# A change to a kernel

A Trainium2 kernel in Tile for eight cores. Each change is traced through the code before it is run; then its result is given, and at the end why.

## The reference

~~~python
import numpy as np
import jax
import jax.numpy as jnp
def _softmax(x, axis=-1):
    return jax.nn.softmax(x, axis=axis)
def _gelu(x):
    return jax.nn.gelu(x, approximate=True)
def _silu(x):
    return jax.nn.silu(x)
def _sigmoid(x):
    return jax.nn.sigmoid(x)
def _layernorm(x, axis=-1, eps=1e-05):
    m = jnp.mean(x, axis=axis, keepdims=True)
    v = jnp.var(x, axis=axis, keepdims=True)
    return (x - m) / jnp.sqrt(v + eps)
def _scatter_add(tgt, idx, src, axis=0):
    return tgt.at[idx].add(src)
def _segment_sum(src, seg, n):
    return jax.ops.segment_sum(src, seg, n)
kernel_name = 'mk_early_fusion_d1_tok_img256_r4_fdeaf4'
def setup_float32(seed: int=0):
    np.random.seed(seed)
    _w = jnp.asarray
    def _rec_inputs():
        import jax
        import jax.numpy as jnp
        _rk = jax.random.key(0)
        x = -7.10856e-05 + 0.999911 * jax.random.normal(jax.random.fold_in(_rk, 1), (8, 64, 128, 64), jnp.float32)
        txt = -0.000161634 + 0.479995 * jax.random.normal(jax.random.fold_in(_rk, 2), (8, 32, 64), jnp.float32)
        return (x, txt)
    x, txt = _rec_inputs()
    def _L0_tok_setup():
        import jax, jax.numpy as jnp
        import numpy as np
        PATCH_LEN = 16
        STRIDE = 8
        PAD = 8
        key = jax.random.key(0)
        k1, k2 = jax.random.split(key)
        x = jax.random.normal(k1, (32, 64, 128, 64), dtype=jnp.float32)
        in_feat = 64 * (PATCH_LEN // 2 + 1) * 2
        W = jax.random.normal(k2, (64, in_feat), dtype=jnp.float32) * 0.02
        return {'x': x, 'W': W}
    _L0_tok_all = _L0_tok_setup()
    _L0_tok_in = {k: v for k, v in _L0_tok_all.items() if k in ('W',)}
    del _L0_tok_all
    def _L0_attn_setup():
        import jax, jax.numpy as jnp
        import numpy as np
        DIM = 64
        NUM_HEADS = 4
        HEAD_DIM = DIM // NUM_HEADS
        SCALE = HEAD_DIM ** (-0.5)
        key = jax.random.key(0)
        k1, k2, k3, k4 = jax.random.split(key, 4)
        B, N, C = (2, 1024, DIM)
        x = jax.random.normal(k1, (B, N, C), dtype=jnp.float32)
        w_qkv = jax.random.normal(k2, (3 * C, C), dtype=jnp.float32) * C ** (-0.5)
        w_proj = jax.random.normal(k3, (C, C), dtype=jnp.float32) * C ** (-0.5)
        b_proj = jax.random.normal(k4, (C,), dtype=jnp.float32) * 0.02
        return {'x': x, 'w_qkv': w_qkv, 'w_proj': w_proj, 'b_proj': b_proj}
    _L0_attn_all = _L0_attn_setup()
    _L0_attn_in = {k: v for k, v in _L0_attn_all.items() if k in ('w_qkv', 'w_proj', 'b_proj')}
    del _L0_attn_all
    def _L0_ffn_setup():
        import jax, jax.numpy as jnp
        import numpy as np
        B, T, D, H, E = (16, 1024, 64, 128, 8)
        key = jax.random.key(0)
        ks = jax.random.split(key, 5)
        x = jax.random.normal(ks[0], (B, T, D), dtype=jnp.float32)
        gate_w = jax.random.normal(ks[1], (D, E), dtype=jnp.float32) * 0.02
        gate_b = jnp.zeros((E,), dtype=jnp.float32)
        W1 = jax.random.normal(ks[2], (E, D, H), dtype=jnp.float32) * 0.02
        b1 = jnp.zeros((E, H), dtype=jnp.float32)
        W2 = jax.random.normal(ks[3], (E, H, D), dtype=jnp.float32) * 0.02
        b2 = jnp.zeros((E, D), dtype=jnp.float32)
        return {'x': x, 'gate_w': gate_w, 'gate_b': gate_b, 'W1': W1, 'b1': b1, 'W2': W2, 'b2': b2}
    _L0_ffn_all = _L0_ffn_setup()
    _L0_ffn_in = {k: v for k, v in _L0_ffn_all.items() if k in ('gate_w', 'gate_b', 'W1', 'b1', 'W2', 'b2')}
    del _L0_ffn_all
    return {'x': x, 'txt': txt, 'L0_tok_W': _L0_tok_in['W'], 'L0_attn_w_qkv': _L0_attn_in['w_qkv'], 'L0_attn_w_proj': _L0_attn_in['w_proj'], 'L0_attn_b_proj': _L0_attn_in['b_proj'], 'L0_ffn_gate_w': _L0_ffn_in['gate_w'], 'L0_ffn_gate_b': _L0_ffn_in['gate_b'], 'L0_ffn_W1': _L0_ffn_in['W1'], 'L0_ffn_b1': _L0_ffn_in['b1'], 'L0_ffn_W2': _L0_ffn_in['W2'], 'L0_ffn_b2': _L0_ffn_in['b2']}
def reference_float32(x, txt, L0_tok_W, L0_attn_w_qkv, L0_attn_w_proj, L0_attn_b_proj, L0_ffn_gate_w, L0_ffn_gate_b, L0_ffn_W1, L0_ffn_b1, L0_ffn_W2, L0_ffn_b2):
    import jax
    import jax.numpy as jnp
    def _L0_tok_ref(x, W):
        import jax, jax.numpy as jnp
        import numpy as np
        PATCH_LEN = 16
        STRIDE = 8
        PAD = 8
        B, C, T, V = x.shape
        xp = jnp.pad(x, ((0, 0), (0, 0), (0, PAD), (0, 0)), mode='edge')
        Tp = T + PAD
        N = (Tp - PATCH_LEN) // STRIDE + 1
        idx = jnp.arange(N)[:, None] * STRIDE + jnp.arange(PATCH_LEN)[None, :]
        patches = xp[:, :, idx, :]
        patches = jnp.transpose(patches, (0, 4, 2, 3, 1))
        xf = jnp.fft.rfft(patches, axis=-2, norm='ortho')
        F = xf.shape[-2]
        x_real = xf.real.reshape(B, V, N, F * C)
        x_imag = xf.imag.reshape(B, V, N, F * C)
        x_emb = jnp.concatenate([x_real, x_imag], axis=-1)
        x_emb = x_emb @ W.T
        return x_emb.reshape(B, V * N, -1)
    def _L0_attn_ref(x, w_qkv, w_proj, b_proj):
        import jax, jax.numpy as jnp
        import numpy as np
        DIM = 64
        NUM_HEADS = 4
        HEAD_DIM = DIM // NUM_HEADS
        SCALE = HEAD_DIM ** (-0.5)
        B, N, C = x.shape
        H, D = (NUM_HEADS, HEAD_DIM)
        qkv = x @ w_qkv.T
        qkv = qkv.reshape(B, N, 3, H, D).transpose(2, 0, 3, 1, 4)
        q, k, v = (qkv[0], qkv[1], qkv[2])
        attn = jnp.einsum('bhnd,bhmd->bhnm', q, k) * SCALE
        attn = jax.nn.softmax(attn, axis=-1)
        out = jnp.einsum('bhnm,bhmd->bhnd', attn, v)
        out = out.transpose(0, 2, 1, 3).reshape(B, N, C)
        out = out @ w_proj.T + b_proj
        return out
    def _L0_ffn_ref(x, gate_w, gate_b, W1, b1, W2, b2):
        import jax, jax.numpy as jnp
        import numpy as np
        B, T, D, H, E = (16, 1024, 64, 128, 8)
        Bb, Tt, Dd = x.shape
        Ee = gate_w.shape[1]
        xf = x.reshape(-1, Dd)
        N = xf.shape[0]
        logits = xf @ gate_w + gate_b
        probs = jax.nn.softmax(logits, axis=-1)
        top2_vals, top2_idx = jax.lax.top_k(probs, 2)
        cw = jnp.zeros((N, Ee), dtype=xf.dtype).at[jnp.arange(N)[:, None], top2_idx].add(top2_vals)
        def step(acc, params):
            w1, bb1, w2, bb2, we = params
            h = jax.nn.gelu(xf @ w1 + bb1, approximate=False)
            y = h @ w2 + bb2
            return (acc + we[:, None] * y, None)
        out, _ = jax.lax.scan(step, jnp.zeros_like(xf), (W1, b1, W2, b2, cw.T))
        return out.reshape(Bb, Tt, Dd)
    h = _L0_tok_ref(x, L0_tok_W)
    h = jnp.concatenate([h, txt], axis=1)
    h = h + _L0_attn_ref(_layernorm(h, axis=-1), L0_attn_w_qkv, L0_attn_w_proj, L0_attn_b_proj)
    h = h + _L0_ffn_ref(_layernorm(h, axis=-1), L0_ffn_gate_w, L0_ffn_gate_b, L0_ffn_W1, L0_ffn_b1, L0_ffn_W2, L0_ffn_b2)
    return h
_drawn_inputs = setup_float32
def setup_float32(seed=0):
    import zlib
    import numpy as np
    out = dict(_drawn_inputs(seed))
    spreads = {'L0_ffn_gate_b': (0.0, 0.1), 'L0_ffn_b1': (0.0, 0.8), 'L0_ffn_b2': (0.0, 0.1)}
    factors = {'L0_ffn_W1': 7.059, 'L0_ffn_W2': 6.027}
    for name, (base, spread) in spreads.items():
        noise = np.random.default_rng([zlib.crc32(name.encode()), seed]).standard_normal(out[name].shape)
        drawn = base * np.exp(spread * noise) if base else spread * noise
        out[name] = jnp.asarray(drawn.astype(out[name].dtype))
    for name, factor in factors.items():
        out[name] = (out[name] * factor).astype(out[name].dtype)
    return out
def setup_inputs():
    return {k: jnp.asarray(v).astype(jnp.bfloat16) for k, v in setup_float32(0).items()}
def reference(**inputs):
    out = reference_float32(**{k: v.astype(jnp.float32) for k, v in inputs.items()})
    return jax.tree.map(lambda v: v.astype(jnp.bfloat16), out)
~~~

## The kernel

This version passes the check below. Parts that the changes do not touch are left out, as marked.

~~~python
import numpy as np
import concourse.bass as bass
import concourse.tile as tile
from concourse import mybir
F32 = mybir.dt.float32
F16 = mybir.dt.float16
BF16 = mybir.dt.bfloat16
I32 = mybir.dt.int32
ALU = mybir.AluOpType
ACTF = mybir.ActivationFunctionType
AX = mybir.AxisListType
ENG = mybir.EngineType
SAFE = (74.0 / 64.0) ** 2
SHIFT = 0.125
def input_shard_spec():
    m = ("core_a", "core_b", "hbm")
    return {"x": (m, None, None, None), "txt": (m, None, None)}
def kernel(tc, ins, outs):
    nc = tc.nc
    x, txt = ins["x"], ins["txt"]
    out = outs[0]
    p = np.arange(16)[None, :]
# ... lines 23 to 41 left out
    ):
        eps = cp.tile([128, 1], F32, name="eps")
        nc.vector.memset(eps[:], 1e-5)
        warm = cp.tile([128, 1], F32, name="warm")
        nc.scalar.activation(warm[:], eps[:], ACTF.Sqrt)
        dft = cp.tile([18, 16], F16, name="dft")
        nc.sync.dma_start(out=dft[:], in_=c_dft[:, :])
        wf = cp.tile([18, 64, 64], BF16, name="wf")
        nc.sync.dma_start(out=wf[:], in_=ins["L0_tok_W"][:, :].rearrange("d (r c) -> r d c", r=18))
        wqkv = cp.tile([64, 3, 64], BF16, name="wqkv")
        tx = cp.tile([32, 64], BF16, name="tx")
        nc.gpsimd.dma_start(out=tx[:], in_=txt[0])
        xs = cp.tile([128, 17, 4, 64], BF16, name="xs")
        xv = x[0].rearrange("c (n h j) v -> h c n (j v)", n=16, h=2, j=4)
        xsf = xs[:].rearrange("p n j v -> p n (j v)")
        cst = cp.tile([128, 324], F16, name="cst")
# ... lines 58 to 67 left out
        w1r = cp.tile([65, 1032], BF16, name="w1r")
# ... lines 69 to 72 left out
        wpn = cp.tile([64, 64], BF16, name="wpn")
        nc.sync.dma_start(out=wpn[:], in_=ins["L0_attn_w_proj"][:, :])
        wpa = cp.tile([65, 64], BF16, name="wpa")
        nc.sync.dma_start(out=wpa[64:65, :], in_=ins["L0_attn_b_proj"][:].unsqueeze(0))
        w2 = cp.tile([128, 8, 64], BF16, name="w2")
        nc.sync.dma_start(out=w2[:], in_=ins["L0_ffn_W2"][:, :, :].rearrange("e k m -> k e m"))
        b2 = cp.tile([8, 64], BF16, name="b2")
        nc.sync.dma_start(out=b2[:], in_=ins["L0_ffn_b2"][:, :])
        wqT = cp.tile([64, 4, 32], BF16, name="wqT")
        wkT = cp.tile([64, 4, 32], BF16, name="wkT")
        nc.vector.memset(wqT[:], 0.0)
        nc.vector.memset(wkT[:], 0.0)
        vbd = cp.tile([128, 4, 17], F16, name="vbd")
        nc.vector.memset(vbd[:], 0.0)
        kbd = cp.tile([128, 4, 32], BF16, name="kbd")
        nc.vector.memset(kbd[:], 0.0)
        qbd = cp.tile([128, 4, 32], BF16, name="qbd")
        nc.vector.memset(qbd[:], 0.0)
        nmx = cp.tile([128, 1056], BF16, name="nmx")
        nc.vector.memset(nmx[:], 0.0)
        kone = cp.tile([128, 1], F32, name="kone")
# ... lines 94 to 96 left out
        qm = cp.tile([128, 4, 1024], BF16, name="qm")
        nc.vector.memset(qm[:], 0.0)
        va = cp.tile([128, 8, 4, 17], F16, name="va")
# ... lines 100 to 102 left out
        wvT = cp.tile([64, 64], BF16, name="wvT")
        for h in range(2):
            nc.gpsimd.tensor_copy(xs[64 * h:64 * h + 64, 16], xs[64:128, 15, 3:4, :].to_broadcast([64, 4, 64]))
        oT = cp.tile([65, 1056], F16, name="oT")
        identb = cp.tile([128, 128], BF16, name="identb")
        x2T = cp.tile([128, 1056], F16, name="x2T")
        w1c = cp.tile([128, 8, 128], F16, name="w1c")
        gwc = cp.tile([64, 8], F16, name="gwc")
        hnT = cp.tile([64, 1056], F16, name="hnT")
        q_sb = cp.tile([128, 1024], BF16, name="q_sb")
        k_sb = cp.tile([128, 1024], BF16, name="k_sb")
        h_sb = cp.tile([128, 9, 64], F32, name="h_sb")
        h1 = cp.tile([128, 9, 64], F32, name="h1")
        obs = {
            0: cp.tile([128, 5, 64], BF16, name="ob0"),
            2: cp.tile([128, 2, 64], BF16, name="ob2"),
            3: cp.tile([128, 2, 64], BF16, name="ob3"),
        }
        wz = cp.tile([128, 512], BF16, name="wz")
        nc.gpsimd.memset(wz[:], 0.0)
        def warm_up(d, n):
            for _ in range(n):
                nc.tensor.matmul(d, lhsT=wz[:, 0:128], rhs=wz[:], start=True, stop=True)
        def keep_warm(n, tag):
            d = misc([128, 512], F32, "kw" + tag)
            warm_up(d[:], n)
        def misc(shape, dt, name):
            return pm.tile(shape, dt, tag="m", name=name)
        def wt_pool(shape, dt, name):
            return po.tile(shape, dt, tag="o", name=name)
        side = []
        def chain(*ops):
            for op in ops:
                op()
                if side:
                    side.pop(0)()
        def stats(src, n, tag, mv=None):
            P = src.shape[0]
            st = wk.tile([128, 4, 6], F32, name="st" + tag, tag="st")
            if mv is None:
                mv = wk.tile([128, 4, 2], F32, name="mv" + tag, tag="mv", bufs=4)
            chain(*[lambda i=i: nc.vector.bn_stats(st[:P, i, :], src[:, i, :]) for i in range(n)])
            chain(*[lambda i=i: nc.vector.bn_aggr(mv[:P, i, :], st[:P, i, :]) for i in range(n)])
            return mv
        def rstd_sqrt(mv, P, n, tag):
            v = wk.tile([128, 5], F32, name="v" + tag, tag="v")
            nc.scalar.activation(v[:P, :n], mv[:P, :n, 1], ACTF.Sqrt, bias=eps[:P])
            return v
        def rstd_recip(v, P, n, tag):
            y = wk.tile([128, 5], F32, name="y" + tag, tag="y", bufs=4)
            nc.vector.reciprocal(y[:P, :n], v[:P, :n])
            return y
        def rstd_act(mv, P, n, tag):
            return rstd_recip(rstd_sqrt(mv, P, n, tag), P, n, tag)
        def rstd_start(mv, P, n, tag):
            v = wk.tile([128, 5], F32, name="v" + tag, tag="v")
            y = wk.tile([128, 5], F32, name="y" + tag, tag="y", bufs=4)
            t = wk.tile([128, 5], F32, name="t" + tag, tag="t")
            ti = wk.tile([128, 5], I32, name="ti" + tag, tag="ti")
            chain(
                lambda: nc.vector.tensor_scalar(v[:P, :n], mv[:P, :n, 1], 1e-5, None, op0=ALU.add),
                lambda: nc.vector.tensor_scalar(ti[:P, :n], v[:P, :n].bitcast(I32), 1, None, op0=ALU.logical_shift_right),
                lambda: nc.vector.tensor_scalar(y[:P, :n].bitcast(I32), ti[:P, :n], -1.0, float(0x5F3759DF), op0=ALU.mult, op1=ALU.add),
            )
            return y, v, t
        def rstd_step(yvt, P, n):
            y, v, t = yvt
            chain(
                lambda: nc.vector.tensor_tensor(t[:P, :n], y[:P, :n], y[:P, :n], op=ALU.mult),
                lambda: nc.vector.scalar_tensor_tensor(t[:P, :n], t[:P, :n], -0.5, v[:P, :n], op0=ALU.mult, op1=ALU.mult),
                lambda: nc.vector.scalar_tensor_tensor(y[:P, :n], t[:P, :n], 1.5, y[:P, :n], op0=ALU.add, op1=ALU.mult),
            )
        def rstd_dve(mv, P, n, tag):
            yvt = rstd_start(mv, P, n, tag)
            rstd_step(yvt, P, n)
            rstd_step(yvt, P, n)
            return yvt[0]
        def apply(src, dst, mv, y, i0, n, pool_from=None):
            P = src.shape[0]
            for i in range(n):
                d, sr = dst[:, i], src[:, i, :]
                if len(d.shape) == 3:
                    sr = sr.unsqueeze(1).to_broadcast([P, 2, 64])
                eng = nc.gpsimd if pool_from is not None and i >= pool_from else nc.vector
                eng.tensor_scalar(d, sr, mv[:P, i0 + i, 0:1], y[:P, i0 + i:i0 + i + 1], op0=ALU.subtract, op1=ALU.mult)
        def transposes(src, n, tag, pool=None):
            P = src.shape[0]
            tp = (pool or misc)([64, 512], F16, "tp" + tag)
            for i in range(n):
                nc.tensor.transpose(tp[:, i * P:(i + 1) * P], src[:, i, :], ident[0:P, 0:P])
            return tp
        M = cp.tile([128, 2, 2, 2, 4, 16], F16, name="M")
        Mv = M[:].rearrange("p g t b j d -> p b j g d t")
        wd = cp.tile([64, 2, 64], BF16, name="wd")
        gr = wt_pool([64, 2, 64], F32, "gr")
        for g in range(2):
# ... lines 199 to 202 left out
            if g == 1:
                nc.vector.tensor_copy(identb[:], ident)
                wt = ps.tile([64, 4, 64], BF16, tag="s", name="wt")
# ... lines 206 to 224 left out
        hself = cp.tile([64, 4], F32, name="hself")
# ... lines 226 to 228 left out
        mv01 = wk.tile([128, 4, 2], F32, name="mvf01", tag="mv", bufs=4)
        hnt = wk.tile([32, 1, 64], F16, name="hnt", tag="hnt")
        def tokens(tiles, hp, t0=0):
            for t, i in enumerate(tiles, t0):
                k = 0
                for b in range(2):
                    for j in range(4):
                        for a in range(2):
                            n = 4 * a + i if i < 4 else 8 + 4 * ((i - 4) // 2) + 2 * a + i % 2
                            nc.tensor.matmul(hp[64 * a:64 * a + 64, t, :], lhsT=xs[:, n + b, j, :], rhs=Mv[:, b, j], start=(k == 0), stop=(k == 7))
                        k += 1
# ... lines 240 to 243 left out
        gk = cp.tile([64, 64], F32, name="gk")
        nc.vector.tensor_tensor(gk[:], gr[:, 1, :], hmask, op=ALU.mult)
        nc.vector.tensor_tensor(gk[:], gr[:, 0, :], gk[:], op=ALU.mult)
        rs = cp.tile([64, 1], F32, name="rs")
# ... lines 248 to 254 left out
        tpk = ps.tile([128, 2, 512], F32, tag="s", name="tpk")
# ... lines 256 to 261 left out
        fm = cp.tile([1, 1], F32, name="fm")
        nc.vector.tensor_reduce(fm[:], fs[:], axis=AX.X, op=ALU.max)
        flag = cp.tile([1, 1], I32, name="flag")
# ... lines 265 to 270 left out
        hn01 = wk.tile([128, 4, 64], F16, name="hn01", tag="hn")
# ... lines 272 to 274 left out
        def front_T(c, hn):
            tp = transposes(hn, 2, f"f{c}")
            nc.vector.tensor_copy(hnT[:, 256 * c:256 * c + 256], tp[:, 0:256])
        def front_qk(c):
            cols = slice(256 * c, 256 * c + 256)
            kp = misc([128, 256], F32, f"kp{c}")
            qp = ps.tile([128, 256], F32, tag="s", name="qp0") if c == 0 else misc([128, 256], F32, f"qp{c}")
            nc.tensor.matmul(kp[:], lhsT=wk2, rhs=hnT[:, cols], start=True, stop=True)
            nc.tensor.matmul(qp[:], lhsT=wq2, rhs=hnT[:, cols], start=True, stop=True)
            return kp, qp
        def front_k(c, kq):
            cols = slice(256 * c, 256 * c + 256)
            if c == 0:
                nc.scalar.activation(k_sb[:, cols], kq[0][:], ACTF.Identity, bias=kone[:])
            else:
                nc.vector.tensor_scalar(k_sb[:, cols], kq[0][:], kone[:], None, op0=ALU.add)
        def front_q(c, kq):
            cols = slice(256 * c, 256 * c + 256)
            if c == 0:
                nc.vector.tensor_copy(q_sb[:, cols], kq[1][:])
            else:
                nc.vector.tensor_tensor(q_sb[:, cols], kq[1][:], nmx[:, cols], op=ALU.add)
            eng = nc.vector if c < 2 else nc.gpsimd
            for h in range(4):
                r = slice(32 * h, 32 * h + 32)
                eng.tensor_copy(qm[r, h, cols], q_sb[r, cols])
        tpx = [ps.tile([64, 512], F16, tag="s", name="tpx0")[:], tpk[0:64, 0, :].bitcast(F16)]
# ... lines 302 to 317 left out
        def row_maxima():
            def sm(shape, dt, name):
                return ps.tile(shape, dt, tag="s", name=name)
            hnB = cp.tile([64, 1056], F16, name="hnB")
            qB = cp.tile([128, 1056], BF16, name="qB")
            kB = cp.tile([128, 1056], BF16, name="kB")
            hb = cp.tile([128, 4, 64], F16, name="hbB")
# ... lines 325 to 332 left out
            for lo in (0, 352, 704):
                qk = ps.tile([128, 2, 512], F32, tag="s", name=f"qkB{lo}")
# ... lines 335 to 338 left out
            nm = cp.tile([128, 4, 32], BF16, name="nmB")
            nc.vector.memset(nm[:], 0.0)
            ma = cp.tile([128, 2], F32, name="maB")
            for t in range(9):
                P = 32 if t == 8 else 128
                for h in range(4):
                    r = slice(32 * h, 32 * h + 32)
                    lq = qB[r, 128 * t:128 * t + P]
                    s = ps.tile([128, 2, 512], F32, tag="s", name=f"sB{t}_{h}")
# ... lines 348 to 366 left out
        def front_v(c):
            vp = misc([128, 2, 64], F32, f"vp{c}")
            for t in range(2):
                nc.tensor.matmul(vp[:, t, :], lhsT=hnT[:, 256 * c + 128 * t:256 * c + 128 * t + 128], rhs=wvT[:], start=True, stop=True)
            nc.vector.tensor_copy(va[:, 2 * c:2 * c + 2, :, 0:16], vp[:].rearrange("p t (h d) -> p t h d", h=4))
        kbd2 = kbd[:].rearrange("p h d -> p (h d)")
# ... lines 373 to 386 left out
        def gen_front23():
            rstd_step(yvt23, 128, 4)
            hn = wk.tile([128, 4, 64], F16, name="hn23", tag="hn")
# ... lines 390 to 411 left out
            wg = misc([128, 8], F32, "wg")
            nc.tensor.matmul(wg[:], lhsT=cen, rhs=w1r[:, 1024:1032], start=True, stop=True)
            nc.vector.tensor_copy(gwc[:], wg[0:64, :])
        T0 = {0: 0, 2: 4, 3: 6, 1: 8}
        NT = {0: 4, 2: 2, 3: 2, 1: 1}
        COL = {0: 0, 2: 512, 3: 768, 1: 1024}
        o_ps = {}
        started = set()
        def av(c, idx, lhsT, rhs):
            if c not in o_ps:
                o_ps[c] = misc([128, 1, 4, 17], F32, "o1") if c == 1 else po.tile([128, 4, 4, 17], F32, tag="o", name=f"o{c}")
            nc.tensor.matmul(o_ps[c][idx], lhsT=lhsT, rhs=rhs, start=c not in started, stop=False, skip_group_check=True)
            started.add(c)
        class Unit:
            def __init__(self, c, qt, nq, kts, hp):
                self.a = (c, qt, nq, kts, hp)
            def S(self):
                c, qt, nq, kts, hp = self.a
                w = 128 * nq
                self.s = ps.tile([128, 2, 512], F32, tag="s", name=f"s{c}_{qt}_{kts[0]}_{hp}")
                for ki, kt in enumerate(kts):
                    for j in range(2):
                        nc.tensor.matmul(self.s[:, j, w * ki:w * ki + w], lhsT=k_sb[:, 128 * kt:128 * kt + 128], rhs=qm[:, 2 * hp + j, 128 * qt:128 * qt + w], start=True, stop=True)
            def E(self):
                c, qt, nq, kts, hp = self.a
                self.p = ppool.tile([128, 2, 512], BF16, tag="pt", name=f"p{c}_{qt}_{kts[0]}_{hp}")
                nc.scalar.activation(self.p[:], self.s[:], ACTF.Exp)
            def AV(self):
                c, qt, nq, kts, hp = self.a
                w = 128 * nq
                for j in range(2):
                    h = 2 * hp + j
                    for ki, kt in enumerate(kts):
                        for t in range(nq):
                            av(c, np.s_[:, qt + t - T0[c], h, :], self.p[:, j, w * ki + 128 * t:w * ki + 128 * t + 128], va[:, kt, h, :])
        class TextKeys:
            def __init__(self, c):
                self.c = c
            def S(self):
                c = self.c
                w = 128 * NT[c]
                self.s = misc([128, 512], F32, f"sx{c}")
                nc.tensor.matmul(self.s[:, 0:w], lhsT=kbd2, rhs=q_sb[:, COL[c]:COL[c] + w], start=True, stop=True)
            def E(self):
                w = 128 * NT[self.c]
                self.p = ppool.tile([128, 512], BF16, tag="pt", name=f"px{self.c}")
                nc.scalar.activation(self.p[:, 0:w], self.s[:, 0:w], ACTF.Exp)
            def AV(self):
                for t in range(NT[self.c]):
                    av(self.c, np.s_[:, t, :, :], self.p[:, 128 * t:128 * t + 128], vbd[:])
        class TextQueries:
            def S(self):
                self.s = ps.tile([128, 8, 128], F32, tag="s", name="st")
                for kt in range(8):
                    nc.tensor.matmul(self.s[:, kt, :], lhsT=k_sb[:, 128 * kt:128 * kt + 128], rhs=qbd2, start=True, stop=True)
                self.s2 = misc([128, 128], F32, "stt")
                nc.tensor.matmul(self.s2[:], lhsT=kbd2, rhs=qbd2, start=True, stop=True)
            def E(self):
                self.p = ppool.tile([128, 8, 128], BF16, tag="pt", name="ptx")
                nc.scalar.activation(self.p[:], self.s[:], ACTF.Exp)
                self.p2 = ppool.tile([128, 128], BF16, tag="ptt", name="ptt", bufs=1)
                nc.scalar.activation(self.p2[:], self.s2[:], ACTF.Exp)
            def AV(self, heads=(0, 1)):
                for h in heads:
                    for kt in range(8):
                        av(1, np.s_[0:32, 0, h, :], self.p[:, kt, 32 * h:32 * h + 32], va[:, kt, h, :])
                    av(1, np.s_[0:32, 0, h, :], self.p2[:, 32 * h:32 * h + 32], vbd[:, h, :])
        cws, cwTs, cwBs = {}, {}, {}
        mvs = {k: cp.tile([128, n, 2], F32, name=f"mv_{k}") for k, n in ((0, 5), (2, 2), (3, 2))}
        zs = {k: cp.tile([128, n, 8], F32, name=f"z_{k}") for k, n in ((0, 5), (2, 2), (3, 2))}
        mks = {k: cp.tile([128, n, 8], F32, name=f"mk_{k}") for k, n in ((0, 5), (2, 2), (3, 2))}
        nc.gpsimd.memset(mvs[0][:], 1.0)
        nc.gpsimd.memset(zs[0][:], 0.0)
        nc.gpsimd.memset(mks[0][:], 0.0)
        WAIT = {0: (2, 1, 2, 1, 1, 2, 1, 2, 2), 2: (2, 1, 1, 1, 1, 1, 1, 1, 1), 3: (1,) * 9}
        cw_dram = {c: nc.dram_tensor(f"cw_dram{c}", [8, w], F16) for c, w in ((0, 128), (1, 32))}
        def post(k):
            parts = [(0, 4, 128, 0), (1, 1, 32, 4)] if k == 0 else [(k, 2, 128, 0)]
            N = 5 if k == 0 else 2
            W = WAIT[k]
            mv, z, mk = mvs[k], zs[k], mks[k]
            h1c, xns, gs = {}, {}, {}
            on = wk.tile([128, 5, 64], F16, name=f"on{k}", tag="on")
            for c, n, P, i0 in parts:
                rc = wk.tile([128, 16], F32, name=f"rc{c}", tag="rc")
                ov = o_ps[c][0:P, 0:n].rearrange("p t h d -> p (t h) d")
                nc.vector.reciprocal(rc[0:P, 0:4 * n], ov[:, :, 16])
                nc.vector.tensor_tensor(
                    on[0:P, i0:i0 + n].rearrange("p t (h d) -> p (t h) d", h=4), ov[:, :, 0:16],
                    rc[0:P, 0:4 * n].unsqueeze(2).to_broadcast([P, 4 * n, 16]), op=ALU.mult)
            yield W[0]
            for c, n, P, i0 in parts:
                tp = transposes(on[0:P, i0:i0 + n], n, f"o{c}")
                nc.vector.tensor_copy(oT[0:64, COL[c]:COL[c] + n * P], tp[:, 0:n * P])
            yield W[1]
            for c, n, P, i0 in parts:
                pj = misc([128, 4, 64], F32, f"pj{c}")
                for t in range(n):
                    nc.tensor.matmul(pj[0:P, t, :], lhsT=oT[:, COL[c] + P * t:COL[c] + P * t + P], rhs=wpa[:], start=True, stop=True)
                h1c[c] = h1[0:P, T0[c]:T0[c] + n, :]
                chain(lambda: nc.vector.tensor_tensor(h1c[c], pj[0:P, 0:n, :], h_sb[0:P, T0[c]:T0[c] + n, :], op=ALU.add))
                stats(h1c[c], n, f"p{c}", mv[0:P, i0:i0 + n])
            yield W[2]
            yvt = rstd_start(mv, 128, N, f"p{k}")
            rstd_step(yvt, 128, N)
            yield W[3]
            rstd_step(yvt, 128, N)
            y = yvt[0]
            yield W[4]
            for c, n, P, i0 in parts:
                xns[c] = wk.tile([128, n, 2, 64], F16, name=f"xn{c}", tag=f"xn{n}")
                apply(h1c[c], xns[c][0:P], mv, y, i0, n, {0: 3, 1: 0}.get(c))
            yield W[5]
            for c, n, P, i0 in parts:
                col = COL[c]
                tx2 = misc([128, 512], F16, f"tx{c}")
                for i in range(n):
                    nc.tensor.transpose(tx2[:, i * P:(i + 1) * P], xns[c][0:P, i].rearrange("p a d -> p (a d)"), ident[0:P, 0:P])
                nc.vector.tensor_scalar(x2T[:, col:col + n * P], tx2[:, 0:n * P], SHIFT, None, op0=ALU.add)
            yield W[6]
            for c, n, P, i0 in parts:
                g = misc([128, 4, 8], F32, f"g{c}")
                for t in range(n):
                    nc.tensor.matmul(g[0:P, t, :], lhsT=x2T[0:64, COL[c] + P * t:COL[c] + P * t + P], rhs=gwc[:], start=True, stop=True)
                m8 = wk.tile([128, 4, 8], F32, name=f"m8{c}", tag="m8")
                for t in range(n):
                    nc.vector.max(m8[0:P, t, :], g[0:P, t, :])
                nc.vector.tensor_tensor(z[0:P, i0:i0 + n], g[0:P, 0:n], m8[0:P, 0:n, 0:1].to_broadcast([P, n, 8]), op=ALU.subtract)
                nc.vector.tensor_tensor(mk[0:P, i0:i0 + n], g[0:P, 0:n], m8[0:P, 0:n, 1:2].to_broadcast([P, n, 8]), op=ALU.is_ge)
            yield W[7]
            th = wk.tile([128, 5, 8], F32, name=f"th{k}", tag="th")[:, 0:N]
            nc.scalar.activation(th, z[:], ACTF.Tanh, scale=0.5)
            dn = wk.tile([128, 5, 8], F32, name=f"dn{k}", tag="dn")[:, 0:N]
            sm = wk.tile([128, 5], F32, name=f"sm{k}", tag="sm")[:, 0:N]
            cw = cp.tile([128, N, 8], F16, name=f"cw{k}")
            ops = [
                lambda: nc.vector.tensor_scalar(dn, th, -1.0, 1.0, op0=ALU.mult, op1=ALU.add),
                lambda: nc.vector.reciprocal(dn, dn),
                lambda: nc.vector.scalar_tensor_tensor(th, th, 1.0, dn, op0=ALU.add, op1=ALU.mult),
                lambda: nc.vector.tensor_reduce(sm, th, axis=AX.X, op=ALU.add),
                lambda: nc.vector.reciprocal(sm, sm),
                lambda: nc.vector.tensor_tensor(th, th, mk[:], op=ALU.mult),
                lambda: nc.vector.tensor_tensor(cw[:], th, sm.unsqueeze(2).to_broadcast([128, N, 8]), op=ALU.mult),
            ]
            side.extend(ops)
            yield W[8]
            for c, n, P, i0 in parts:
                cws[c] = cw[:, i0:i0 + n]
                ct = misc([8, 512], F16, f"ct{c}")
                for t in range(n):
                    nc.tensor.transpose(ct[:, P * t:P * t + P], cws[c][0:P, t, :], ident[0:P, 0:P])
                cwT = cp.tile([8, 512], F16, name=f"cwT{c}")
# ... lines 564 to 567 left out
            if k == 0:
                for c, w in ((1, 32), (0, 128)):
                    cwB = cp.tile([128, 8, w], F16, name=f"cwB{c}")
                    nc.sync.dma_start(out=cwB[:], in_=cw_dram[c][:, :].unsqueeze(0).to_broadcast([128, 8, w]))
                    cwBs[c] = cwB
        class Moe:
            def __init__(self, c, t):
                self.c, self.t, self.P, self.n = c, t, (32 if c == 1 else 128), f"{c}_{t}"
                self.late = c > 1 and t == 0
            def up(self):
                P, c0 = self.P, COL[self.c] + self.P * self.t
                self.s = ps.tile([128, 2, 4, 128], F32, tag="s", name="m" + self.n)
                for e in range(8):
                    j = e % 2
                    nc.tensor.matmul(self.s[:, j, e // 2, 0:P], lhsT=w1c[64 * j:64 * j + 64, e, :], rhs=x2T[64 * j:64 * j + 64, c0:c0 + P], start=True, stop=True)
            def gelu(self):
                P = self.P
                self.hid = wk.tile([128, 2, 4, 128], BF16, name="hid" + self.n, tag="hid", bufs=5)
                nc.scalar.activation(self.hid[:, :, :, 0:P], self.s[:, :, :, 0:P], ACTF.Gelu)
            def down(self):
                P = self.P
                self.y = misc([128, 8, 64], F32, "y" + self.n)
                for e in range(8):
                    nc.tensor.matmul(self.y[0:P, e, :], lhsT=self.hid[:, e % 2, e // 2, 0:P], rhs=w2[:, e, :], start=True, stop=True)
            def scale(self):
                P = self.P
                self.ys = wk.tile([128, 8, 64], BF16, name="ys" + self.n, tag="ys", bufs=3)
                nc.vector.tensor_tensor(self.ys[0:P], self.y[0:P], cws[self.c][0:P, self.t, :].unsqueeze(2).to_broadcast([P, 8, 64]), op=ALU.mult)
            def start_acc(self):
                P = self.P
                self.a = (misc if self.late else wt_pool)([128, 64], F32, "acc" + self.n)
                nc.tensor.matmul(self.a[0:P], lhsT=cwTs[self.c][:, P * self.t:P * self.t + P], rhs=b2[:], start=True, stop=False)
            def acc(self):
                P = self.P
                self.start_acc()
                for e in range(8):
                    nc.tensor.matmul(self.a[0:P], lhsT=identb[0:P, 0:P], rhs=self.ys[0:P, e, :], start=False, stop=(e == 7))
            def pool_scale(self):
                P = self.P
                self.hs = wk.tile([128, 2, 4, 128], BF16, name="hs" + self.n, tag="hs", bufs=3)
                cw = cwBs[self.c][:].rearrange("p (m j) q -> p j m q", j=2)
                for j in range(2):
                    nc.gpsimd.tensor_tensor(self.hs[:, j, :, 0:P], self.hid[:, j, :, 0:P], cw[:, j], op=ALU.mult)
            def direct(self):
                P = self.P
                self.start_acc()
                for e in range(8):
                    nc.tensor.matmul(self.a[0:P], lhsT=self.hs[:, e % 2, e // 2, 0:P], rhs=w2[:, e, :], start=False, stop=(e == 7))
            def fin(self):
                P, c, t = self.P, self.c, self.t
                ob = obs[0][0:P, 4, :] if c == 1 else obs[c][:, t, :]
                nc.vector.tensor_tensor(ob, self.a[0:P], h1[0:P, T0[c] + t, :], op=ALU.add)
        ov0 = out[:, 0:1024, :].rearrange("r (v s a t) d -> s a v r (t d)", v=64, s=2, a=2, t=4)
        ovr = out[:, 0:1024, :].rearrange("r (v q a t) d -> q a v r (t d)", v=64, q=4, a=2, t=2)
        def ship(c):
            n = NT[c]
            F = 320 if c == 0 else 64 * n
            every = cp.tile([128, 8, F], BF16, name=f"every{c}")
            with tc.collective(replica_groups=[list(range(8))], shared_outs=[every[:]], sems=1) as cc:
                (recv,) = cc.sems
                inc = cc.remote_dma_broadcast_einops(every[:], obs[c][:].rearrange("p t d -> p (t d)"), remote_sem=recv, repeat="R p f -> S p R f")
                cc.wait_inc(recv, inc, acquire=[every[:]])
            for a in range(2):
                dst = ov0[0][a] if c == 0 else ovr[c][a]
                nc.sync.dma_start(out=dst, in_=every[64 * a:64 * a + 64, :, 0:64 * n])
            if c == 0:
                nc.sync.dma_start(out=out[:, 1024:1056, :].rearrange("r p d -> p r d"), in_=every[0:32, :, 256:320])
        units = []
        for kts in ((0, 1),):
            units += [Unit(0, 0, 2, kts, 0), Unit(0, 0, 2, kts, 1), Unit(0, 2, 2, kts, 0), Unit(0, 2, 2, kts, 1)]
        for kt in range(2, 8):
            if kt == 7:
                units += [TextKeys(0), TextQueries()]
            units += [Unit(0, 0, 4, (kt,), 0), Unit(0, 0, 4, (kt,), 1)]
        e1 = len(units)
        units += [Unit(2, 4, 2, (0, 1), 0), Unit(2, 4, 2, (0, 1), 1)]
        for k in range(2, 8, 2):
            units += [Unit(2, 4, 2, (k, k + 1), 0), Unit(2, 4, 2, (k, k + 1), 1)]
        units += [TextKeys(2)]
        e2 = len(units)
        units += [Unit(3, 6, 2, (0, 1), 0), Unit(3, 6, 2, (0, 1), 1)]
        for k in range(2, 8, 2):
            units += [Unit(3, 6, 2, (k, k + 1), 0), Unit(3, 6, 2, (k, k + 1), 1)]
        units += [TextKeys(3)]
        fill = []
        def text_rest(unit):
            unit.AV((2, 3))
            yield 1
        def advance():
            for e in list(fill):
                e[1] -= 1
                if e[1] <= 0:
                    w = next(e[0], None)
                    if w is None:
                        fill.remove(e)
                    else:
                        e[1] = w
        units[0].S()
        kq1 = front_qk(1)
        units[0].E()
        front_q(1, kq1)
        units[1].S()
        units[1].E()
        front_v(0)
        units[2].S()
        front_k(1, kq1)
        front_v(1)
        units[0].AV()
        fill.append([gen_front23(), 0])
        nu = len(units)
        for u in range(2, nu):
            if u == e1:
                units[u - 1].AV()
            if u + 1 < nu:
                units[u + 1].S()
            units[u].E()
            if u != e1:
                units[u - 1].AV()
            for k, e in ((0, e1), (2, e2)):
                if u == e:
                    fill.append([post(k), 0])
            if isinstance(units[u - 1], TextQueries):
                fill.append([text_rest(units[u - 1]), 1])
            if u + 1 < nu:
                advance()
        T = [Moe(1, 0), Moe(0, 0), Moe(0, 1), Moe(0, 2), Moe(0, 3), Moe(2, 0), Moe(2, 1), Moe(3, 0), Moe(3, 1)]
        p3 = post(3)
        p2 = fill.pop()[0]
        assert not fill
        def drain_side():
            while side:
                side.pop(0)()
        T[0].up()
        next(p2)
        units[-1].AV()
        T[1].up()
        next(p3)
        keep_warm(4, "a")
        T[0].gelu()
        T[0].pool_scale()
        T[1].gelu()
        next(p2)
        T[1].pool_scale()
        next(p3)
        T[2].up()
        next(p3)
        keep_warm(2, "b")
        next(p3)
        T[2].gelu()
        T[3].up()
        T[3].gelu()
        T[2].down()
        T[4].up()
        T[4].gelu()
        T[2].scale()
        next(p3)
        drain_side()
        T[3].down()
        T[5].up()
        T[5].gelu()
        next(p3)
        T[3].scale()
        T[2].acc()
        T[2].fin()
        T[4].down()
        T[6].up()
        T[6].gelu()
        next(p3)
        next(p2, None)
        T[0].direct()
        T[0].fin()
        T[3].acc()
        T[4].scale()
        T[3].fin()
        next(p3)
        T[7].up()
        T[5].down()
        T[8].up()
        next(p3)
        T[7].gelu()
        T[8].gelu()
        T[4].acc()
        T[4].fin()
        T[1].direct()
        T[1].fin()
        ship(0)
        T[6].down()
        T[5].scale()
        T[5].acc()
        chain(T[6].scale, T[5].fin, T[6].acc, T[6].fin)
        drain_side()
        ship(2)
        T[7].down()
        next(p3, None)
        T[7].scale()
        T[7].acc()
        T[8].down()
        T[7].fin()
        T[8].scale()
        T[8].acc()
        T[8].fin()
        ship(3)
~~~

## The check

Each version is built for the chip and then run in the instruction-level simulator with its race detector on. The run must end, and the outputs must be finite and agree with the reference within bounds. A version can fail by a data race, a semaphore race, a deadlock, NaN or inf, wrong values, a read of memory that it has not written, or a refusal by the build. The simulator fills memory that was never written with NaN and refuses most reads of bytes that still belong to an earlier tile. Tile gives a tile its slot at its first write; tiles of one tag take their slots in the order in which the code first writes them, while other ready work may be reordered; a deadlock over slots is found when the kernel is built.

## Change 1, to the kernel above

~~~diff
--- before.py
+++ after.py
@@ -445,20 +445,19 @@
                         for t in range(nq):
                             av(c, np.s_[:, qt + t - T0[c], h, :], self.p[:, j, w * ki + 128 * t:w * ki + 128 * t + 128], va[:, kt, h, :])
         class TextKeys:
-            def __init__(self, c):
-                self.c = c
+            def __init__(self, cs, qt):
+                self.cs, self.qt = cs, qt
             def S(self):
-                c = self.c
-                w = 128 * NT[c]
-                self.s = misc([128, 512], F32, f"sx{c}")
-                nc.tensor.matmul(self.s[:, 0:w], lhsT=kbd2, rhs=q_sb[:, COL[c]:COL[c] + w], start=True, stop=True)
+                self.s = misc([128, 512], F32, f"sx{self.qt}")
+                nc.tensor.matmul(self.s[:], lhsT=kbd2, rhs=q_sb[:, 128 * self.qt:128 * self.qt + 512], start=True, stop=True)
             def E(self):
-                w = 128 * NT[self.c]
-                self.p = ppool.tile([128, 512], BF16, tag="pt", name=f"px{self.c}")
-                nc.scalar.activation(self.p[:, 0:w], self.s[:, 0:w], ACTF.Exp)
-            def AV(self):
-                for t in range(NT[self.c]):
-                    av(self.c, np.s_[:, t, :, :], self.p[:, 128 * t:128 * t + 128], vbd[:])
+                self.p = ppool.tile([128, 512], BF16, tag="px", name=f"px{self.qt}", bufs=1)
+                nc.scalar.activation(self.p[:], self.s[:], ACTF.Exp)
+            def AV(self, c=None):
+                c = self.cs[0] if c is None else c
+                for t in range(NT[c]):
+                    k = T0[c] + t - self.qt
+                    av(c, np.s_[:, t, :, :], self.p[:, 128 * k:128 * k + 128], vbd[:])
         class TextQueries:
             def S(self):
                 self.s = ps.tile([128, 8, 128], F32, tag="s", name="st")
@@ -471,7 +470,7 @@
                 nc.scalar.activation(self.p[:], self.s[:], ACTF.Exp)
                 self.p2 = ppool.tile([128, 128], BF16, tag="ptt", name="ptt", bufs=1)
                 nc.scalar.activation(self.p2[:], self.s2[:], ACTF.Exp)
-            def AV(self, heads=(0, 1)):
+            def AV(self, heads=(0,)):
                 for h in heads:
                     for kt in range(8):
                         av(1, np.s_[0:32, 0, h, :], self.p[:, kt, 32 * h:32 * h + 32], va[:, kt, h, :])
@@ -483,8 +482,33 @@
         nc.gpsimd.memset(mvs[0][:], 1.0)
         nc.gpsimd.memset(zs[0][:], 0.0)
         nc.gpsimd.memset(mks[0][:], 0.0)
-        WAIT = {0: (2, 1, 2, 1, 1, 2, 1, 2, 2), 2: (2, 1, 1, 1, 1, 1, 1, 1, 1), 3: (1,) * 9}
+        WAIT = {0: (2, 1, 2, 1, 1, 2, 1, 2, 3), 2: (1, 1, 1, 1, 1, 1, 1, 1, 1), 3: (1,) * 9}
         cw_dram = {c: nc.dram_tensor(f"cw_dram{c}", [8, w], F16) for c, w in ((0, 128), (1, 32))}
+        def post_head(on, mv, h1c, parts):
+            for c, n, P, i0 in parts:
+                rc = wk.tile([128, 16], F32, name=f"rc{c}", tag="rc")
+                ov = o_ps[c][0:P, 0:n].rearrange("p t h d -> p (t h) d")
+                nc.vector.reciprocal(rc[0:P, 0:4 * n], ov[:, :, 16])
+                nc.vector.tensor_tensor(
+                    on[0:P, i0:i0 + n].rearrange("p t (h d) -> p (t h) d", h=4), ov[:, :, 0:16],
+                    rc[0:P, 0:4 * n].unsqueeze(2).to_broadcast([P, 4 * n, 16]), op=ALU.mult)
+            yield
+            for c, n, P, i0 in parts:
+                tp = transposes(on[0:P, i0:i0 + n], n, f"o{c}")
+                nc.vector.tensor_copy(oT[0:64, COL[c]:COL[c] + n * P], tp[:, 0:n * P])
+            yield
+            for c, n, P, i0 in parts:
+                pj = misc([128, 4, 64], F32, f"pj{c}")
+                for t in range(n):
+                    nc.tensor.matmul(pj[0:P, t, :], lhsT=oT[:, COL[c] + P * t:COL[c] + P * t + P], rhs=wpa[:], start=True, stop=True)
+                h1c[c] = h1[0:P, T0[c]:T0[c] + n, :]
+                chain(lambda: nc.vector.tensor_tensor(h1c[c], pj[0:P, 0:n, :], h_sb[0:P, T0[c]:T0[c] + n, :], op=ALU.add))
+                stats(h1c[c], n, f"p{c}", mv[0:P, i0:i0 + n])
+            yield
+        def post_text():
+            on = wk.tile([128, 5, 64], F16, name="ont", tag="on")
+            for _ in post_head(on, mvs[0], {}, [(1, 1, 32, 4)]):
+                yield 1
         def post(k):
             parts = [(0, 4, 128, 0), (1, 1, 32, 4)] if k == 0 else [(k, 2, 128, 0)]
             N = 5 if k == 0 else 2
@@ -492,26 +516,12 @@
             mv, z, mk = mvs[k], zs[k], mks[k]
             h1c, xns, gs = {}, {}, {}
             on = wk.tile([128, 5, 64], F16, name=f"on{k}", tag="on")
-            for c, n, P, i0 in parts:
-                rc = wk.tile([128, 16], F32, name=f"rc{c}", tag="rc")
-                ov = o_ps[c][0:P, 0:n].rearrange("p t h d -> p (t h) d")
-                nc.vector.reciprocal(rc[0:P, 0:4 * n], ov[:, :, 16])
-                nc.vector.tensor_tensor(
-                    on[0:P, i0:i0 + n].rearrange("p t (h d) -> p (t h) d", h=4), ov[:, :, 0:16],
-                    rc[0:P, 0:4 * n].unsqueeze(2).to_broadcast([P, 4 * n, 16]), op=ALU.mult)
-            yield W[0]
-            for c, n, P, i0 in parts:
-                tp = transposes(on[0:P, i0:i0 + n], n, f"o{c}")
-                nc.vector.tensor_copy(oT[0:64, COL[c]:COL[c] + n * P], tp[:, 0:n * P])
-            yield W[1]
-            for c, n, P, i0 in parts:
-                pj = misc([128, 4, 64], F32, f"pj{c}")
-                for t in range(n):
-                    nc.tensor.matmul(pj[0:P, t, :], lhsT=oT[:, COL[c] + P * t:COL[c] + P * t + P], rhs=wpa[:], start=True, stop=True)
-                h1c[c] = h1[0:P, T0[c]:T0[c] + n, :]
-                chain(lambda: nc.vector.tensor_tensor(h1c[c], pj[0:P, 0:n, :], h_sb[0:P, T0[c]:T0[c] + n, :], op=ALU.add))
-                stats(h1c[c], n, f"p{c}", mv[0:P, i0:i0 + n])
-            yield W[2]
+            head = post_head(on, mv, h1c, parts[:1])
+            for n in range(3):
+                next(head)
+                yield W[n]
+            if k == 0:
+                h1c[1] = h1[0:32, 8:9, :]
             yvt = rstd_start(mv, 128, N, f"p{k}")
             rstd_step(yvt, 128, N)
             yield W[3]
@@ -570,10 +580,10 @@
                     cwB = cp.tile([128, 8, w], F16, name=f"cwB{c}")
                     nc.sync.dma_start(out=cwB[:], in_=cw_dram[c][:, :].unsqueeze(0).to_broadcast([128, 8, w]))
                     cwBs[c] = cwB
+        accs = {}
         class Moe:
             def __init__(self, c, t):
                 self.c, self.t, self.P, self.n = c, t, (32 if c == 1 else 128), f"{c}_{t}"
-                self.late = c > 1 and t == 0
             def up(self):
                 P, c0 = self.P, COL[self.c] + self.P * self.t
                 self.s = ps.tile([128, 2, 4, 128], F32, tag="s", name="m" + self.n)
@@ -594,8 +604,10 @@
                 self.ys = wk.tile([128, 8, 64], BF16, name="ys" + self.n, tag="ys", bufs=3)
                 nc.vector.tensor_tensor(self.ys[0:P], self.y[0:P], cws[self.c][0:P, self.t, :].unsqueeze(2).to_broadcast([P, 8, 64]), op=ALU.mult)
             def start_acc(self):
-                P = self.P
-                self.a = (misc if self.late else wt_pool)([128, 64], F32, "acc" + self.n)
+                P, g = self.P, self.c if self.c > 1 else 0
+                if g not in accs:
+                    accs[g] = misc([128, 2, 64], F32, f"acc{g}") if g else wt_pool([128, 5, 64], F32, "acc0")
+                self.a = accs[g][:, 4 if self.c == 1 else self.t, :]
                 nc.tensor.matmul(self.a[0:P], lhsT=cwTs[self.c][:, P * self.t:P * self.t + P], rhs=b2[:], start=True, stop=False)
             def acc(self):
                 P = self.P
@@ -613,10 +625,11 @@
                 self.start_acc()
                 for e in range(8):
                     nc.tensor.matmul(self.a[0:P], lhsT=self.hs[:, e % 2, e // 2, 0:P], rhs=w2[:, e, :], start=False, stop=(e == 7))
-            def fin(self):
-                P, c, t = self.P, self.c, self.t
-                ob = obs[0][0:P, 4, :] if c == 1 else obs[c][:, t, :]
-                nc.vector.tensor_tensor(ob, self.a[0:P], h1[0:P, T0[c] + t, :], op=ALU.add)
+        def fin(c):
+            n = NT[c]
+            nc.vector.tensor_tensor(obs[c][:, 0:n, :], accs[c][:, 0:n, :], h1[:, T0[c]:T0[c] + n, :], op=ALU.add)
+            if c == 0:
+                nc.vector.tensor_tensor(obs[0][0:32, 4, :], accs[0][0:32, 4, :], h1[0:32, 8, :], op=ALU.add)
         ov0 = out[:, 0:1024, :].rearrange("r (v s a t) d -> s a v r (t d)", v=64, s=2, a=2, t=4)
         ovr = out[:, 0:1024, :].rearrange("r (v q a t) d -> q a v r (t d)", v=64, q=4, a=2, t=2)
         def ship(c):
@@ -636,23 +649,23 @@
         for kts in ((0, 1),):
             units += [Unit(0, 0, 2, kts, 0), Unit(0, 0, 2, kts, 1), Unit(0, 2, 2, kts, 0), Unit(0, 2, 2, kts, 1)]
         for kt in range(2, 8):
-            if kt == 7:
-                units += [TextKeys(0), TextQueries()]
+            if kt == 6:
+                units += [TextKeys((0,), 0), TextQueries()]
             units += [Unit(0, 0, 4, (kt,), 0), Unit(0, 0, 4, (kt,), 1)]
         e1 = len(units)
-        units += [Unit(2, 4, 2, (0, 1), 0), Unit(2, 4, 2, (0, 1), 1)]
-        for k in range(2, 8, 2):
+        tk = TextKeys((2, 3), 4)
+        for k in range(0, 8, 2):
             units += [Unit(2, 4, 2, (k, k + 1), 0), Unit(2, 4, 2, (k, k + 1), 1)]
-        units += [TextKeys(2)]
+            if k == 2:
+                units += [tk]
         e2 = len(units)
-        units += [Unit(3, 6, 2, (0, 1), 0), Unit(3, 6, 2, (0, 1), 1)]
-        for k in range(2, 8, 2):
+        for k in range(0, 8, 2):
             units += [Unit(3, 6, 2, (k, k + 1), 0), Unit(3, 6, 2, (k, k + 1), 1)]
-        units += [TextKeys(3)]
         fill = []
         def text_rest(unit):
-            unit.AV((2, 3))
-            yield 1
+            for h in range(1, 4):
+                unit.AV((h,))
+                yield 1
         def advance():
             for e in list(fill):
                 e[1] -= 1
@@ -683,9 +696,14 @@
             units[u].E()
             if u != e1:
                 units[u - 1].AV()
+            if u == e2 + 1:
+                tk.AV(3)
             for k, e in ((0, e1), (2, e2)):
                 if u == e:
-                    fill.append([post(k), 0])
+                    if k:
+                        fill.insert(0, [post(2), 1])
+                    else:
+                        fill.extend([[post_text(), 0], [post(0), 0]])
             if isinstance(units[u - 1], TextQueries):
                 fill.append([text_rest(units[u - 1]), 1])
             if u + 1 < nu:
@@ -698,72 +716,68 @@
             while side:
                 side.pop(0)()
         T[0].up()
+        units[-1].AV()
+        next(p3)
         next(p2)
-        units[-1].AV()
         T[1].up()
-        next(p3)
-        keep_warm(4, "a")
+        keep_warm(2, "a")
         T[0].gelu()
         T[0].pool_scale()
+        next(p3)
         T[1].gelu()
+        T[1].pool_scale()
         next(p2)
-        T[1].pool_scale()
+        keep_warm(1, "b")
         next(p3)
         T[2].up()
-        next(p3)
-        keep_warm(2, "b")
-        next(p3)
         T[2].gelu()
+        next(p3)
         T[3].up()
         T[3].gelu()
+        T[4].up()
         T[2].down()
-        T[4].up()
+        T[2].scale()
         T[4].gelu()
-        T[2].scale()
         next(p3)
         drain_side()
-        T[3].down()
         T[5].up()
         T[5].gelu()
-        next(p3)
-        T[3].scale()
+        T[3].down()
+        next(p3)
         T[2].acc()
-        T[2].fin()
-        T[4].down()
         T[6].up()
         T[6].gelu()
-        next(p3)
+        T[3].scale()
+        next(p3)
+        T[4].down()
         next(p2, None)
+        next(p3)
+        T[7].up()
+        T[7].gelu()
+        T[4].scale()
+        T[3].acc()
         T[0].direct()
-        T[0].fin()
-        T[3].acc()
-        T[4].scale()
-        T[3].fin()
-        next(p3)
-        T[7].up()
+        T[1].direct()
         T[5].down()
+        next(p3)
         T[8].up()
-        next(p3)
-        T[7].gelu()
         T[8].gelu()
         T[4].acc()
-        T[4].fin()
-        T[1].direct()
-        T[1].fin()
+        chain(T[5].scale)
+        T[6].down()
+        T[5].acc()
+        chain(T[6].scale, lambda: fin(0))
         ship(0)
-        T[6].down()
-        T[5].scale()
-        T[5].acc()
-        chain(T[6].scale, T[5].fin, T[6].acc, T[6].fin)
+        T[6].acc()
+        T[7].down()
         drain_side()
+        fin(2)
         ship(2)
-        T[7].down()
         next(p3, None)
         T[7].scale()
+        T[8].down()
         T[7].acc()
-        T[8].down()
-        T[7].fin()
         T[8].scale()
         T[8].acc()
-        T[8].fin()
+        fin(3)
         ship(3)
~~~

### Trace

1. Hunks in order.
 - `TextKeys`: one S of 512 columns of `q_sb` from `128 * self.qt`; `px` moves from tag "pt" to its own tag "px" with `bufs=1`; AV takes a group `c`.
 - `TextQueries.AV`: default is one head instead of two.
 - `WAIT`: the last entry for 0 goes from 2 to 3, the first for 2 from 2 to 1.
 - `post_head`/`post_text`: the text part (c = 1) of post(0)'s first three stages becomes a generator of its own, tile "ont", tag "on".
 - `Moe.start_acc`: shared PSUM tiles `acc0` [128,5,64] (tag "o") and `acc2`/`acc3` [128,2,64] (tag "m"); `fin(c)` per group.
 - Unit list: text units before kt 6; `tk` inside group 2; no text unit at the end.
 - Loop: `tk.AV(3)` at `e2 + 1`; `post(2)` inserted at the front of `fill`; `text_rest` in three steps.
 - Tail: reordered calls.

2. Unit indices. 4 units for kts (0,1); kt 2 to 5 give 8 more, so `TextKeys` is 12 and `TextQueries` 13; kt 6 and 7 give 14 to 17; e1 = 18. Group 2: 18 to 21, `tk` = 22, 23 to 26; e2 = 27. Group 3: 27 to 34; nu = 35. `advance()` runs for u = 2 to 33.

3. Are text logits indexed right? For `tk`, qt = 4: c = 2 gives k = 4 + t - 4 = 0, 1; c = 3 gives k = 2, 3. Columns 512 to 1023 match `COL` 512 and 768. [128,512] F32 is 2048 bytes, one bank. `px4` is last read at u = 28 by `tk.AV(3)`, and `px0` at u = 13, before `px4` is written at u = 22. Closed by `k = T0[c] + t - self.qt`.

4. Does `tk.S`, at u = 21, see `q_sb` columns 768 on? The caller of `front_q(3)` is in left-out lines of `gen_front23`; the same holds for the writers of `kbd`, read at u = 11 now instead of 13. Not decided here. The keys for `TextQueries.S` at u = 12 are safer: kt 6 now and in the old order lies in chunk 3, whose keys the old code already read at u = 11.

5. Is `o1` complete before `post_text` reads it? Head 0 comes at u = 14; `text_rest` gives heads 1, 2, 3 at u = 14, 15, 16 and ends at 17. `post_text` starts at u = 18. `o0` is complete as well, since at u == e1 `units[u - 1].AV()` comes first. Closed.

6. Does post(0) see the text rows? `post_text` runs its stages at u = 18, 19, 20, so `mvs[0]` row 4 and `h1` tile 8 are written at u = 20. `rstd_start` over N = 5 is reached in step 7 at u = 23. Closed by `h1c[1] = h1[0:32, 8:9, :]` naming the bytes written there.

7. When does each stage of post(0) run? Waits (2,1,2,1,1,2,1,2,3), first at u = 18: reciprocal 18, transposes 20, projection 21, `rstd_start` 23, second step 24, apply 25, tx 27, gate 28, Tanh and `side.extend(ops)` 30, and the stage after `yield W[8]` at 33. u = 33 is the last `advance()`, so post(0) does finish and `assert not fill` holds.

8. When does post(2) run? `fill.insert(0, [post(2), 1])` at u = 27, and the same trip's `advance()` decrements 1 to 0 and runs it. All its waits are 1: reciprocal 27, transposes 28, projection and stats 29, `rstd_start` plus a step 30, second step 31, apply 32, tx 33. Three nexts are left for the tail, and the tail has them: `next(p2)` twice and `next(p2, None)`.

9. Question: are the seven ops that post(0) puts into `side` at u = 30 all emitted before u = 33? They are emitted only by `chain`, one after each chained op, or by `drain_side()`, which is called only in the tail. The last op is the sole writer of `cw`: `nc.vector.tensor_tensor(cw[:], th, sm...)`.
 Because post(2) sits at index 0, `for e in list(fill)` runs it before post(0) on each trip. At u = 29 its five chained ops find `side` empty. At u = 30 its 3 + 3 chained ops run first, again with `side` empty; only then does post(0) execute `side.extend(ops)`.
 At u = 31 `rstd_step` chains three ops: three pops (the dn affine, its reciprocal, the th product). At u = 32 `apply` calls `eng.tensor_scalar` directly, no chain. At u = 33 the tx stage issues transposes and one `nc.vector.tensor_scalar`, no chain. Four ops remain: the sum, its reciprocal, the mask product and the write of `cw`.

10. Could another generator pop the rest? `text_rest` and `post_text` ended at u = 17 and 21. `gen_front23` is partly left out; its one printed `rstd_step` is in its first stage, and its printed end writes `gwc`, which the gate stage at u = 28 reads. No `chain` in the main loop's printed lines helps: `Unit` methods do not use it. For comparison, the old schedule put the ops in at u = 30 with post(0) ahead; post(2)'s projection stage then popped five at u = 30 and its `rstd_start` the last two at u = 31, before the read at u = 32. So the old count was exactly served, and the new order takes it away.

11. What does post(0) do at u = 33? `cws[c] = cw[:, i0:i0 + n]`, then `nc.tensor.transpose(ct[:, P * t:P * t + P], cws[c][0:P, t, :], ...)`. `cw0` is a fresh `cp.tile` with no memset, and no instruction written before this point in program order stores to it. The left-out lines 564 to 567 follow these transposes and cannot write it before them. The deferred write first appears when p3's projection stage chains, in the tail. Tile derives dependencies from the order of the trace, so the later write becomes a write after a read, not a producer. The transposes read a tile that has no data.

12. Remaining places. Shared `acc0`: its groups are issued one after another (T[2], T[3], T[0], T[1], T[4]), each stopped before the next start. The Trainium skill's PSUM page says a first matmul clears bits, not data, over the bank, so finished columns survive; 5 × 64 × 4 = 1280 bytes fit one bank. `fin(0)` comes after all five, `fin(2)` after T[6].acc, `fin(3)` after T[8].acc. Post(2)'s own seven ops enter in the tail and `drain_side()` precedes `next(p2, None)`. Nothing further fails there.

13. Weighing. The certain fault is the read of `cw0` at u = 33, met on every schedule because the tile has no earlier writer. NaN would be only its consequence, in the combine weights of groups 0 and 1. The first failure forecast is a read of memory never written; the unseen `q_sb` and `kbd` timing is a lesser uncertainty.

Verdict before the run: it reads memory that it has not written, or goes out of bounds (chance of passing: 5 in 100).

### Result

The version produced NaN or inf.

~~~text
concourse.bass_interp.WorkerFailure: Worker process crashed during simulation: 1 (exit code 1), 2 (exit code 1), 3 (exit code 1), 4 (exit code 1), 5 (exit code 1), 6 (exit code 1), 7 (exit code 1), 8 (exit code 1)
Worker 1 raised bass_rust.NonfiniteError: ct0_1673 has 4096 nan elements, 100%
(The other workers' errors are in this exception's `raised`, and on stderr.)
~~~

## Trying a fix

Steps 9 to 11 found this fault. `ct0` is [8, 512], the message's 4096 elements; its transposes at u = 33 read `cw0` while `cw0`'s only writer still waits in `side`. The repair must emit all queued ops before that read, whatever order `fill` runs in.

~~~diff
--- before.py
+++ after.py
@@ -566,4 +566,6 @@
             side.extend(ops)
             yield W[8]
+            while side:
+                side.pop(0)()
             for c, n, P, i0 in parts:
                 cws[c] = cw[:, i0:i0 + n]
~~~

The four ops left at u = 33 now precede the transposes, so `cw0` has its writer in the trace. For post(2) and post(3) the loop finds `side` empty, because the tail has already emptied it. No tile is added, so slot counts stay. The remaining risk is hidden: `kbd` is zeroed, so keys read too early at u = 11 would give wrong values without NaN. Its writers are left out; this weighs moderately. Chance of passing: 85 in 100.

The patched version passed the check.

The run confirms that with `side` emptied after `yield W[8]`, `cw0` is written before the transposes, and that no hidden fault shows in the check; the patched version was not run on a chip. The patch cures the fault and keeps the change. It gives up only the interleaving of the last four closures with chained ops. Putting post(2) behind post(0) in `fill` should also serve, with six pops at u = 30 and one at 31, untested.

## Why change 1 failed

The rule comes from the code: a deferred closure must be emitted before its reader, since Tile takes dependencies from the order of the trace. Before the change no drain protected these lines, only the position of post(0) ahead of post(2) and the count of step 10: five pops at u = 30 and two at 31, before the read at 32. On a chip (not run) the code shows harm: the transposes would take leftover bytes as combine weights.

The trace in hindsight. The forecast named the fault and its place rightly; its verdict gave the failure as a read of unwritten memory, while the check reported the NaN that follows from that read, which step 13 had named as the consequence. Steps 9 and 11 decided it. Step 4 rested on left-out lines about `q_sb` and `kbd`; the patched version keeps those accesses unchanged and passes, which settles that doubt in the simulator only. The shared accumulators of step 12 also remain in the patched version.

To carry over. When a change moves generators that fill or drain a shared queue of deferred instructions, check that the closure that writes a tile is emitted before the first instruction that reads it: count the pops in list order on each trip, or empty the queue ahead of that read.
